# A change to a kernel

A Trainium2 kernel in raw Bass. Each change is traced through the code before it is run; then its result is given, and at the end why.

## The inputs

From the reference program:

~~~python
kernel_name = 'mk_gnn_preln_d4_gnn_r8_7b6047'
~~~

The reference program's inputs, by name, type and shape:

~~~text
x: float32 [6250, 128]
src: int32 [200000]
dst: int32 [200000]
edge_attr_20: float32 [200000, 20]
edge_type_64: int32 [200000]
edge_weight1: float32 [200000, 1]
L0_gnn_W1: float32 [128, 128]
L0_gnn_b1: float32 [128]
L0_gnn_W2: float32 [128, 128]
L0_gnn_b2: float32 [128]
L1_gnn_W_in: float32 [128, 128]
L1_gnn_W_f1: float32 [20, 128]
L1_gnn_b_f1: float32 [128]
L1_gnn_W_f2: float32 [128, 128]
L1_gnn_b_f2: float32 [128]
L1_gnn_W_o1: float32 [128, 128]
L1_gnn_b_o1: float32 [128]
L1_gnn_W_o2: float32 [128, 128]
L1_gnn_b_o2: float32 [128]
L2_gnn_Wl: float32 [128, 128]
L2_gnn_bl: float32 [128]
L2_gnn_Wr: float32 [128, 128]
L2_gnn_br: float32 [128]
L2_gnn_We: float32 [1, 128]
L2_gnn_att: float32 [128]
L2_gnn_bias_out: float32 [128]
L2_gnn_bn_gamma: float32 [128]
L2_gnn_bn_beta: float32 [128]
L3_gnn_rel_embed_weight: float32 [64, 128]
L3_gnn_W: float32 [128, 128]
~~~

## The kernel

This version passes the check below. Parts that the changes do not touch are left out, as marked.

~~~python
from contextlib import ExitStack
import concourse.bass as bass
from concourse import mybir
F32 = mybir.dt.float32
BF16 = mybir.dt.bfloat16
I32 = mybir.dt.int32
ALU = mybir.AluOpType
ACT = mybir.ActivationFunctionType
AX = mybir.AxisListType.X
P = 128
NODES = 6250
D = 128
EDGES = 200000
RBF = 20
NTYPE = 64
LOG2 = 0.6931471805599453
WIN = (NODES + P - 1) // P
WP = WIN + 1
LAST = NODES - (WIN - 1) * P
KG = 4
GE = KG * P
U = 4
NG = (EDGES // GE + 1 + WIN + U - 1) // U * U
# ... lines 24 to 26 left out
EP = P * J
FULL = EDGES // J
REST = EDGES - FULL * J
RW = 4
C_WT, C_SRC, C_DST, C_TYPE = 0, 1, 2, 3
TURNS = NG // (2 * U)
MW = 132
M_SRC, M_DST, M_TYPE = 128, 129, 130
NOWHERE = WP * P
BIG = 2.0 ** 100
LOW = -(2.0 ** 90)
FAR = float(1 << 22)
NL = NG + 5 * U
# ... lines 40 to 47 stand in the diff
        self.counts = {}
    def __call__(self, sem):
        return self.counts.get(sem.name, 0)
    def cleared(self, sems):
        for sem in sems:
            self.counts[sem.name] = 0
    def passed(self, n, *sems):
        for sem in sems:
            self.counts[sem.name] = self(sem) + n
def program(nc, x, src, dst, attr, etype, weight, W1, b1, W2, b2, W_in, W_f1, b_f1, W_f2, b_f2,
            W_o1, b_o1, W_o2, b_o2, Wl, bl, Wr, br, We, att, bias_out, bn_g, bn_b, rel, WT3, out):
    since = Since()
    top = ExitStack()
    def sb(stack, name, shape, dt=F32):
        return stack.enter_context(nc.sbuf_tensor(name, shape, dt))
    def pb(stack, name, shape, dt=F32):
        return stack.enter_context(nc.psum_tensor(name, shape, dt))
    def sem(name, stack=top):
        return stack.enter_context(nc.semaphore(name))
    def dram(name, shape, dt=F32):
        return nc.dram_tensor(name, shape, dt, kind="Internal").ap()
    with top:
        erec = dram("edge_records", [2 * EP, RW])
        eattr = dram("edge_attributes", [2 * EP, RBF])
        esrc = dram("edge_sources", [2 * EP, 1], I32)
        epos = dram("edge_positions", [2 * EP, 1], I32)
        tpos = dram("target_positions", [EP, 1], I32)
        mrec = dram("message_records", [EP, MW])
        table3 = dram("split_table", [WP * P, 3 * D], BF16)
# ... lines 77 to 84 stand in the diff
        ident = sb(top, "ident", [P, P])
        ident_b = sb(top, "ident_b", [P, P], BF16)
        apart_b = sb(top, "apart_b", [P, P], BF16)
        before = sb(top, "before", [P, P])
# ... lines 89 to 91 left out
        gbase = [sb(top, f"gbase{o}", [P, NL]) for o in range(2)]
# ... lines 93 to 99 left out
        rows = {}
# ... lines 101 to 108 left out
        part_id, part_i = sb(top, "part_id", [P, 2]), sb(top, "part_i", [P, 1], I32)
# ... lines 110 to 112 left out
        loaded, made, cast, chain, stored = (sem(n) for n in ("loaded", "made", "cast", "chain", "stored"))
# ... lines 114 to 119 left out
        with nc.Block() as block:
# ... lines 121 to 135 left out
            def _(pool):
                pool.iota(iota_i[:, :], pattern=[[1, P]], base=0, channel_multiplier=0).then_inc(made, 1)
                pool.iota(part_i[:, :], pattern=[[0, 1]], base=0, channel_multiplier=1).then_inc(made, 1)
                pool.memset(ident[:, :], 0.0).then_inc(made, 1)
                pool.memset(before[:, :], 1.0).then_inc(made, 1)
                pool.wait_ge(made, 4)
                pool.affine_select(out=ident[:, :], in_=ident[:, :], compare_op=ALU.not_equal, fill=1.0,
                                   base=0, pattern=[[-1, P]], channel_multiplier=1).then_inc(made, 1)
                pool.affine_select(out=before[:, :], in_=before[:, :], compare_op=ALU.is_ge, fill=0.0,
                                   base=-1, pattern=[[1, P]], channel_multiplier=-1).then_inc(made, 1)
            @block.vector
            def _(dve):
                dve.wait_ge(made, 6)
                nc.vector.tensor_copy(iota_b[:, :], iota_i[:, :]).then_inc(cast, 1)
                link(dve, nc.vector.tensor_copy(iota_f[:, :], iota_i[:, :]))
                nc.vector.tensor_scalar(half_less[:, :], iota_f[:, 0:WP + 1], -1.0, 0.5, ALU.mult, ALU.add).then_inc(cast, 1)
                nc.vector.tensor_copy(ident_b[:, :], ident[:, :]).then_inc(cast, 1)
                nc.vector.tensor_scalar(apart_b[:, :], ident[:, :], BIG, -BIG, ALU.mult, ALU.add).then_inc(cast, 1)
# ... lines 154 to 160 left out
                nc.vector.tensor_copy(part_id[:, 0:1], part_i[:, :])
                link(dve, nc.vector.tensor_scalar(part_i[:, :], part_i[:, :], NTYPE - 1, None, ALU.bitwise_and))
                link(dve, nc.vector.tensor_copy(part_id[:, 1:2], part_i[:, :]))
        k = Kit()
# ... lines 165 to 171 stand in the diff
        k.weights, k.rows, k.wide, k.w_f1, k.bf1, k.rel2, k.part_id = weights, rows, wide, w_f1, bf1, rel2, part_id
        k.banks = pb(top, "banks", [P, 8, 512])
        k.psum = [k.banks[:, i, :] for i in range(8)]
# ... lines 175 to 177 left out
        k.attr_copied = sem("attr_copied")
# ... lines 179 to 182 left out
        k.near = sb(top, "near", [P, WP, 3 * D], BF16)
        k.stat = [sb(top, f"stat{i}", [P, WIN]) for i in range(2)]
        k.top, k.stored, k.begun, k.loading = top, stored, sem("begun"), sem("loading")
        k.stage = {n: sem(n) for n in (
            "staged", "turned", "turned_sb", "multiplied", "epilogued", "bulk_act", "bulk_pe",
            "rel_ready", "onehot_ready", "onehot_turned", "onehotT_ready", "summed", "added",
            "attr_turned", "attrT_ready", "hidden_ready", "size_ready", "exps_ready", "logs_ready", "positive_ready",
# ... lines 190 to 199 stand in the diff
        layernorm_relu(k)
        publish(k, k.hs, True)
        segment_sums(k, 0)
# ... lines 203 to 240 left out
def pack_edges(k):
    nc, link, sem, sb = k.nc, k.link, k.sem, k.sb
# ... lines 243 to 284 left out
            def _(pool):
                ri = rec[:, :, :].bitcast(I32)
                for i, col in ((1, C_DST), (0, C_SRC), (2, C_TYPE)):
                    pool.wait_ge(end_in[i], 48)
                    nc.gpsimd.tensor_copy(ri[:, :, col], ends[i][:, :]).then_inc(packed, 1)
                pool.wait_ge(end_in[3], 48)
                nc.gpsimd.tensor_copy(rec[:, :, C_WT], e_wt[:, :]).then_inc(packed, 1)
            @block.scalar
            def _(act):
                act.wait_ge(windowed, 2)
                for w in range(WP + 1):
                    act.wait_ge(signed, w)
                    nc.scalar.activation(seen[1][:, :], win[1][:, :], ACT.Sign, bias=k.half_less[:, w:w + 1],
                                         accum_out=signs[:, w:w + 1]).then_inc(signed, 1)
            @block.tensor
            def _(pe):
                pe.wait_ge(windowed, 1)
                nc.tensor.matmul(k.psum[0][0:P - 1, 0:1], k.ident_b[:, 1:P], win[0][:, 0:1], start=True, stop=True)\
                    .then_inc(turned_up, 1)
                pe.wait_ge(found, 1)
                nc.tensor.matmul(k.psum[1][:, 0:2], k.ones[:, :], dropped[:, :], start=True, stop=True).then_inc(turned_up, 1)
                for o in range(2):
                    pe.wait_ge(counted, o + 1)
                    nc.tensor.matmul(k.psum[2 + o][:, 0:WP], k.ones[:, :], own_count[o][:, :], start=True, stop=True)\
                        .then_inc(turned_up, 1)
# ... lines 310 to 361 left out
            def _(pool):
                pool.iota(gi_i[:, :], pattern=[[1, KG]], base=0, channel_multiplier=KG).then_inc(numbered, 1)
# ... lines 364 to 419 left out
        earlier, attr_out = sem("earlier"), sem("attr_out")
# ... lines 421 to 425 left out
            def _(pe):
                nc.tensor.matmul(k.psum[0][:, 0:WP], k.before[:, :], own_count[0][:, :], start=True, stop=True).then_inc(earlier, 1)
# ... lines 428 to 495 left out
            def _(pe):
                nc.tensor.matmul(k.psum[0][:, 0:WP], k.before[:, :], own_count[1][:, :], start=True, stop=True).then_inc(earlier, 1)
            @block.vector
            def _(dve):
                link(dve, nc.vector.memset(k.src_id, -1.0))
                link(dve, nc.vector.memset(k.src_base, 0.0))
                nc.vector.tensor_copy(by_turn(k.src_id), k.iota_f[:, 0:WP])
                dve.wait_ge(earlier, 2)
                link(dve, nc.vector.scalar_tensor_tensor(by_turn(k.src_base), k.psum[0][:, 0:WP], -1.0, first[1][:, :],
                                                         ALU.add, ALU.add))
# ... lines 506 to 512 left out
        def _(dve):
            nc.vector.memset(xs[:, WIN - 1, :], 0.0).then_inc(zeroed, 1)
            dve.wait_ge(x_in, 1)
            link(dve, nc.vector.tensor_copy(k.valid[:, :], valid_i[:, :]))
            link(dve, nc.vector.tensor_scalar(k.valid[:, :], k.valid[:, :], float(LAST), None, ALU.is_lt))
            link(dve, nc.vector.memset(k.near[:, WIN, :], 0.0))
        @block.gpsimd
        def _(pool):
            pool.iota(valid_i[:, :], pattern=[[0, 1]], base=0, channel_multiplier=1).then_inc(x_in, 1)
        @block.sync
        def _(sp):
            sp.wait_ge(zeroed, 1)
            sp.wait_ge(x_in, 1)
            sp.dma_start(xs[:, 0:WIN - 1, :], k.x[0:(WIN - 1) * P, :].rearrange("(w p) d -> p w d", p=P)).then_inc(x_in, 16)
            sp.dma_start(xs[0:LAST, WIN - 1, :], k.x[(WIN - 1) * P:NODES, :]).then_inc(x_in, 16)
            sp.wait_ge(x_in, 33)
# ... lines 529 to 549 left out
        def _(act):
            act.wait_ge(by_act, b + 1)
            nc.scalar.activation(stat[1][:, :], stat[1][:, :], ACT.Sqrt).then_inc(by_act, 1)
# ... lines 553 to 557 left out
        def _(dve):
            parts = [k.near[:, 0:WIN, i * D:(i + 1) * D] for i in range(3)]
            split3(nc, lambda ins: k.link(dve, ins), *parts, t[:, :, :], k.acc[:, 0:WIN, 0:D])
# ... lines 561 to 568 left out
        def _(sp):
            if split:
                sp.dma_start(k.table3.rearrange("(w p) c -> p w c", p=P), k.near[:, :, :]).then_inc(out, 16)
                sp.wait_ge(out, b + 16)
            else:
                sp.dma_start(k.table[0:WIN * P, :].rearrange("(w p) c -> p w c", p=P), t[:, :, :]).then_inc(out, 16)
                sp.dma_start(k.table[WIN * P:WP * P, :], k.ones[:, :]).then_inc(out, 16)
                sp.wait_ge(out, b + 32)
    k.since.passed(16 if split else 32, out)
TILES = 7
def node_product(k, W, bias, src, dst, how, add=None):
# ... lines 580 to 629 left out
        def _(act):
            with act.Fori(0, turns) as i:
                act.wait_ge(turned, t + i + 1)
                nc.scalar.activation(k.staging_t[:, :], all_banks[:, 0:n], ACT.Copy).then_inc(turned_sb, 1)
# ... lines 634 to 644 left out
        def _(act):
            nc.scalar.activation(soft, hs[:, :, :], ACT.Abs).then_inc(by_act, 1)
            act.wait_ge(by_act, b + 1)
            nc.scalar.activation(soft, soft, ACT.Exp, scale=-1.0).then_inc(by_act, 1)
            act.wait_ge(by_act, b + 2)
            nc.scalar.activation(soft, soft, ACT.Ln, bias=1.0).then_inc(by_act, 1)
        @block.vector
        def _(dve):
            dve.wait_ge(by_act, b + 3)
            link(dve, nc.vector.tensor_scalar(hs[:, :, :], hs[:, :, :], 0.0, -LOG2, ALU.max, ALU.add))
            link(dve, nc.vector.tensor_tensor(hs[:, :, :], hs[:, :, :], soft, ALU.add))
    k.since.passed(3, by_act)
def clear(k):
    sems = [*k.stage.values(), *k.rows_in]
# ... lines 659 to 662 left out
        def _(dve):
            dve.sem_clear(range(nums[0], nums[-1] + 1))
    k.since.cleared(sems)
class Counts:
    def __init__(self, eng):
        self.eng, self.kept = eng, {}
    def turn(self):
# ... lines 670 to 678 left out
        self.sems = [k.stage[name] for name in leads]
        self.lead = dict(zip([sem.name for sem in self.sems], leads.values()))
        assert not any(k.since(sem) for sem in self.sems)
        k.since.passed(1, *self.sems)
    def start(self, eng, *sems):
        for sem in sems:
            eng.sem_inc(sem, CREDIT - self.lead[sem.name])
    def wait(self, eng, now, sem, g, a, behind=0):
        eng.wait_ge(sem, now(g, a - behind + 1 + CREDIT - self.lead[sem.name]))
def skewed(eng, *stages, counts=None, turn=U):
# ... lines 689 to 701 left out
def per_slot(since, sems, each, lead):
    for u, sem in enumerate(sems):
        since.passed(each * in_slot(u, lead), sem)
def window(eng, k, o, g):
    return bass.ds(eng.value_load(k.glist[o][0:1, 0, bass.ds(g, 1)], min_val=0, max_val=WIN), 1)
def first_edge(eng, k, o, g):
    return eng.value_load(k.glist[o][0:1, 1, bass.ds(g, 1)], min_val=0, max_val=EDGES + (EP if o == 0 else 0))
def segment_sums(k, o):
    nc, st = k.nc, k.stage
    rel_ready, onehot_ready, summed, added, kept = (st[x] for x in ("rel_ready", "onehot_ready", "summed", "added", "kept"))
# ... lines 712 to 731 stand in the diff
            unit = k.psum[3][:, 0:1]
            pos, pos_i = k.sb(own, "src_pos", [P, J]), k.sb(own, "src_pos_i", [P, J], I32)
            ranked, pos_ready, pos_out = k.sem("src_ranked", own), k.sem("src_pos_ready", own), k.sem("src_pos_out", own)
        with nc.Block() as block:
            @block.sync
            def _(sp):
# ... lines 738 to 766 stand in the diff
                        sp.dma_start(k.epos[half * EP:(half + 1) * EP, :].rearrange("(p j) a -> p (j a)", p=P), pos_i[:, :])\
                            .then_inc(pos_out, 16)
                    sp.wait_ge(pos_out, 32)
            if o == 0:
                @block.gpsimd
                def _(pool):
                    now = Counts(pool)
                    def gather(g, a):
                        u = a % U
                        pool.wait_ge(k.rows_in[u], now(g, s_row[u] + 16 * (a // U + 1), 16 // U))
                        pool.wait_ge(summed, now(g, s_sum + a + 1))
                        pool.sem_inc(k.begun, 1)
                        for q in range(KG):
                            pool.indirect_dma_start(
                                far[:, u, q, :], None, k.table3[:, :],
# ... lines 782 to 808 stand in the diff
                def one_hot(g, a):
# ... lines 810 to 823 stand in the diff
                    dve.wait_ge(summed, now(g, s_sum + U + a + 1))
                    dve.wait_ge(added, now(g, s_add + 2 + a))
                    dve.wait_ge(kept, now(g, s_kept + a + 1))
                    nc.vector.scalar_tensor_tensor(cur[:, u, :], cur[:, (u - 1) % U, :], k.gsame[o][:, bass.ds(g + a, 1)],
                                                   k.psum[a % 2][:, 0:D], ALU.mult, ALU.add).then_inc(added, 1)
                def rank(g, a):
                    w = bass.ds(g, 1)
                    id_col, base_col = k.src_id[:, w], k.src_base[:, w]
                    if a == 0:
                        nc.vector.tensor_scalar(mine[:, :], k.src_win[:, :], id_col, None, ALU.is_equal).then_inc(ranked, 2)
# ... lines 834 to 846 left out
                skewed(dve, (HOT, one_hot), (ADD, add), *(((0, lambda g, a: None if isinstance(g, int) else rank(g, a)),) if o == 0 else ()),
                       counts=now, turn=2 * U)
                if o == 0:
                    dve.wait_ge(ranked, NG)
                    nc.vector.tensor_copy(pos_i[:, :], pos[:, :]).then_inc(pos_ready, 1)
            @block.scalar
            def _(act):
                now = Counts(act)
                act.sem_inc(kept, U)
                def keep(g, a):
                    act.wait_ge(added, now(g, s_add + 2 + a + 1))
                    act.sem_inc(k.loading, 1)
                    act.wait_ge(kept, now(g, s_kept + U + a))
# ... lines 860 to 873 stand in the diff
                now = Counts(pe)
                def total(g, a):
                    u = a % U
                    pe.wait_ge(onehot_ready, now(g, s_hot + a + 1))
                    pe.wait_ge(added, now(g, s_add + a + 1))
                    if o == 0:
                        pe.wait_ge(k.pool_done[u], now(g, s_pool[u] + 16 * KG * (a // U + 1), 16 * KG // U))
                    for q in range(KG):
                        for part in range(3 if o == 0 else 1):
                            rhs = far[:, u, q, part * D:(part + 1) * D] if o == 0 else rows[:, u, q, 0:D]
# ... lines 884 to 906 stand in the diff
def filter_messages(k):
    nc, st = k.nc, k.stage
    ATTR, HIDDEN, POSITIVE, HOT, TURN, SOFT, FILTER, MESSAGE = 6, 5, 4, 4, 3, 2, 1, 0
    LOAD, SLOTS = 7, 2 * U
    stages = Stages(k, dict(
# ... lines 912 to 914 left out
    (attr_turned, attrT_ready, hidden_ready, size_ready, exps_ready, logs_ready, positive_ready, rel_ready, onehot_ready,
     onehot_turned, onehotT_ready, soft_ready, far_ready, filter_ready, off_ready, index_ready, biased, message_ready) = \
        stages.sems
    wait, start = stages.wait, stages.start
# ... lines 919 to 922 left out
    with ExitStack() as own:
        sb = lambda name, shape, dt=F32: k.sb(own, name, shape, dt)
        rows, pos = sb("f_rows", [P, SLOTS, KG, RW]), sb("f_pos", [P, SLOTS, KG], I32)
        attr = sb("f_attr", [P, SLOTS, KG, RBF])
        rows_in = [k.sem(f"f_rows_in{u}", own) for u in range(SLOTS)]
        rel, hot = sb("f_rel", [P, SLOTS, KG]), sb("f_hot", [P, U, KG, P], BF16)
        hot_t, attr_t = sb("f_hot_t", [P, U, GE], BF16), sb("f_attr_t", [RBF, 2, GE])
# ... lines 930 to 940 left out
        with nc.Block() as block:
            @block.sync
            def _(sp):
# ... lines 944 to 948 left out
                def load(g, a):
                    u = a % SLOTS
                    wait(sp, now, message_ready, g, a, SLOTS)
                    e0 = first_edge(sp, k, 0, g + a)
# ... lines 953 to 1084 left out
def near_rows(pe, k, o, g, ps, hot_t, ready, value, stop=True):
# ... lines 1086 to 1093 left out
def attention(k, layer):
    nc, st, o = k.nc, k.stage, layer
    HOT, TURN, SCORE, MAX, SUM, ADD = 5, 4, 3, 2, 1, 0
    NEAR = TURN if o == 0 else SCORE
    stages = Stages(k, dict(rel_ready=HOT, kinds_ready=HOT, onehot_ready=HOT, onehot_turned=TURN, onehotT_ready=TURN,
                            edge_term=NEAR, near_ready=NEAR, in1=SCORE, in2=SCORE, in3=SCORE, edge_dot=SCORE, scores=SCORE,
                            spread=MAX, group_max=MAX, exp_in=MAX, weighed=MAX, shrink=MAX, prob_turned=MAX, prob_ready=SUM,
                            summed=SUM, added=ADD))
    (rel_ready, kinds_ready, onehot_ready, onehot_turned, onehotT_ready, edge_term, near_ready, in1, in2, in3, edge_dot,
     scores, spread, group_max, exp_in, weighed, shrink, prob_turned, prob_ready, summed, added) = stages.sems
    wait, start = stages.wait, stages.start
# ... lines 1105 to 1107 left out
    width, key, other = (RW, C_DST, C_SRC) if o == 0 else (MW, M_SRC, M_DST)
    records = k.erec if o == 0 else k.mrec
    HW = P if o == 0 else P + NTYPE
    We, att = k.wide["We"][0], k.wide["att"][0]
    XW = D + 4
    with ExitStack() as own:
        sb = lambda name, shape, dt=F32: k.sb(own, f"{name}{o}", shape, dt)
        rows, rel, hide = sb("a_rows", [P, U, KG, width]), sb("a_rel", [P, U, KG]), sb("a_hide", [P, U, KG])
        kind = sb("a_kind", [P, U, KG])
        hot, hot_t = sb("a_hot", [P, U, KG, HW], BF16), sb("a_hot_t", [P, U, GE], BF16)
        kind_t = sb("a_kind_t", [NTYPE, 2, GE], BF16) if o else None
# ... lines 1119 to 1121 left out
        raw, score = sb("a_raw", [P, KG]), sb("a_score", [P, U, KG])
        gmax = sb("a_gmax", [P, 1])
        before, bounded, factor = sb("a_before", [P, U]), sb("a_bounded", [P, U]), sb("a_factor", [P, U])
# ... lines 1125 to 1127 left out
        near_ps, spread_ps, prob_ps, sum_ps = k.psum[1:3], k.psum[3:5], k.psum[5], k.psum[6:8]
        with nc.Block() as block:
# ... lines 1130 to 1273 left out
            def _(pe):
# ... lines 1275 to 1294 left out
                def sums(g, a):
# ... lines 1296 to 1302 left out
                def rows_near(g, a):
# ... lines 1304 to 1310 left out
                    wait(pe, now, onehotT_ready, g, a)
                    for q in range(KG):
                        cols = slice(q * P, (q + 1) * P)
# ... lines 1314 to 1319 left out
                    last.then_inc(near_ready, 1)
                def turn_prob(g, a):
                    b = a % 2
                    wait(pe, now, weighed, g, a)
# ... lines 1324 to 1326 left out
                skewed(pe, (MAX, spreads), *(((SUM, sums), (TURN, turn), (NEAR, rows_near)) if o == 0 else
                                             ((NEAR, rows_near), (SUM, sums), (TURN, turn))),
                       (MAX, turn_prob), counts=now, turn=2 * U)
    per_slot(k.since, k.rows_in, 16, LOADS)
# ... lines 1331 to 1349 stand in the diff
        gmax, before, factor = sb("gmax", [P, 1]), sb("before", [P, S]), sb("factor", [P, S])
# ... lines 1351 to 1370 stand in the diff
                    sp.wait_ge(kept, now(g, 16 * (S + a), 16))
                    sp.sem_inc(k.loading, 1)
                    w = window(sp, k, o, g + a)
# ... lines 1374 to 1393 stand in the diff
            def _(dve):
                now = Counts(dve)
                k.link(dve, nc.vector.memset(k.acc[:, :, :], 0.0))
                k.link(dve, nc.vector.memset(k.acc[:, :, D + 1:D + 2], -LOW))
# ... lines 1398 to 1413 stand in the diff
                    wait(dve, now, edge_term, g, a)
                    wait(dve, now, scores, g, a, 1)
                    for q in range(KG):
                        last = nc.vector.scalar_tensor_tensor(
                            work[:, q, :], near_ps[b][:, q * D:(q + 1) * D], 1.0, far[:, u, q, 0:D], ALU.mult, ALU.mult,
                            accum_out=raw[:, q:q + 1])
# ... lines 1420 to 1426 stand in the diff
                def running_max(g, a):
                    u, f = a % S, bass.ds(g + a, 1)
                    past = cur[:, (u - 1) % S, D + 1:D + 2]
                    wait(dve, now, exp_in, g, a, 1)
# ... lines 1431 to 1437 stand in the diff
                        .then_inc(exp_in, 1)
                def weigh(g, a):
                    u, b = a % S, a % 2
# ... lines 1441 to 1447 stand in the diff
                    u, b = a % S, a % 2
                    wait(dve, now, summed, g, a)
                    wait(dve, now, shrink, g, a)
# ... lines 1451 to 1461 stand in the diff
                    nc.scalar.activation(near_ps[b], near_ps[b], ACT.Tanh).then_inc(edge_term, 1)
                def exps(g, a):
                    u = a % S
                    wait(act, now, exp_in, g, a)
                    wait(act, now, prob_ready, g, a, S)
                    nc.scalar.activation(prob[:, u, :], score[:, u, :], ACT.Exp, bias=cur[:, u, D + 1:D + 2]).then_inc(weighed, 1)
# ... lines 1468 to 1478 stand in the diff
                    wait(pe, now, onehotT_ready, g, a)
                    wait(pe, now, scores, g, a, H)
                    for q in range(KG):
                        span = slice(q * P, (q + 1) * P)
                        for part in range(3):
                            nc.tensor.matmul(near_ps[b][:, span], hot_t[:, h, span], k.near[:, w, part * D:(part + 1) * D]
                                             .rearrange("p a d -> p (a d)"), start=part == 0, stop=False)
                        nc.tensor.matmul(near_ps[b][:, span], kind_t[:, h, span], k.rel2[:, 0:D], start=False, stop=False)
                        last = nc.tensor.matmul(near_ps[b][:, span], kind_t[0:NTYPE, h, span], k.rel2[0:NTYPE, D:2 * D],
                                                start=False, stop=True)
                    last.then_inc(near_ready, 1)
                def spreads(g, a):
# ... lines 1491 to 1497 stand in the diff
                    wait(pe, now, prob_ready, g, a)
                    wait(pe, now, added, g, a, 2)
                    for q in range(KG):
# ... lines 1501 to 1507 stand in the diff
    b, p = k.since(by_act), k.since(by_pe)
    full = [P, WIN, D]
    spread = lambda t: t.unsqueeze(1).to_broadcast(full)
    with ExitStack() as own:
        part, mean = k.sb(own, "bn_part", [P, D]), k.sb(own, "bn_mean", [P, D])
        scale = k.sb(own, "bn_scale", [P, D])
        with nc.Block() as block:
            @block.vector
            def _(dve):
# ... lines 1517 to 1521 left out
                nc.vector.tensor_tensor(hs[:, :, :], hs[:, :, :], spread(k.wide["bias_out"][0][:, :]), ALU.add).then_inc(by_act, 1)
# ... lines 1523 to 1541 left out
            def _(act):
                act.wait_ge(by_act, b + 1)
                nc.scalar.activation(hs[:, :, :], hs[:, :, :], ACT.Gelu).then_inc(by_act, 1)
                act.wait_ge(by_act, b + 3)
                nc.scalar.activation(scale[:, :], scale[:, :], ACT.Sqrt).then_inc(by_act, 1)
            @block.tensor
            def _(pe):
                for i in range(2):
                    pe.wait_ge(by_pe, p + 2 * i + 1)
                    nc.tensor.matmul(k.psum[0][:, 0:D], k.ones[:, :], part[:, :], start=True, stop=True).then_inc(by_pe, 1)
# ... lines 1552 to 1558 left out
        col, row, top = k.sb(own, "top_col", [P, 1]), k.sb(own, "top_row", [1, 1]), k.sb(own, "top_all", [P, 1])
# ... lines 1560 to 1578 left out
            def _(act):
                act.wait_ge(by_act, b + 1)
                nc.scalar.activation(stat[0][:, :], stat[0][:, :], ACT.Exp).then_inc(by_act, 1)
            @block.tensor
            def _(pe):
                pe.wait_ge(by_pe, p + 1)
                nc.tensor.transpose(k.psum[0][0:1, 0:P], col[:, :], k.ident[:, :]).then_inc(by_pe, 1)
                pe.wait_ge(by_pe, p + 3)
                nc.tensor.matmul(k.psum[1][:, 0:1], k.ones[0:1, :], row[:, :], start=True, stop=True).then_inc(by_pe, 1)
# ... lines 1588 to 1594 left out
        def _(sp):
            sp.dma_start(k.out[0:(WIN - 1) * P, :].rearrange("(w p) d -> p w d", p=P), k.xs[:, 0:WIN - 1, :]).then_inc(out, 16)
            sp.dma_start(k.out[(WIN - 1) * P:NODES, :], k.xs[0:LAST, WIN - 1, :]).then_inc(out, 16)
            sp.wait_ge(out, b + 32)
# ... lines 1599 to 1618 left out
~~~

## The check

Each version is built for the chip and then run in the instruction-level simulator with its race detector on. The run must end, and the outputs must be finite and agree with the reference within bounds. A version can fail by a data race, a semaphore race, a deadlock, NaN or inf, wrong values, a read of memory that it has not written, or a refusal by the build. The simulator fills memory that was never written with NaN and refuses most reads of bytes that still belong to an earlier tile.

## Change 1, to the kernel above

~~~diff
--- before.py
+++ after.py
@@ -40,8 +40,6 @@
 ATTR_PARTS = [slice(i * EDGES // 8, (i + 1) * EDGES // 8) for i in range(8)]
 LOADS = 6
 CREDIT = 16
-COLS, COL_DST, COL_HIDE, COL_REL, COL_KIND = 16, 0, 4, 8, 12
-NS = NG + 4 * U
 GP = NL // KG
 class Since:
     def __init__(self):
@@ -77,8 +75,6 @@
         table = dram("node_table", [WP * P, D])
         lists = dram("group_lists", [2, 2, NL], I32)
         bases = dram("group_bases", [2, NL])
-        skeys = dram("source_keys", [NS, 2 * GE], BF16)
-        scols = dram("source_columns", [NS * P, COLS])
         iota_b = sb(top, "iota_b", [P, P], BF16)
         iota_i = sb(top, "iota_i", [P, P], I32)
         iota_f, half_less = sb(top, "iota_f", [P, P]), sb(top, "half_less", [P, WP + 1])
@@ -165,7 +161,7 @@
         k.nc, k.since, k.link, k.chain, k.linked, k.sem, k.sb, k.pb = nc, since, link, chain, linked, sem, sb, pb
         k.x, k.out = x, out
         k.src, k.dst, k.attr, k.etype, k.weight = src, dst, attr, etype, weight
-        k.erec, k.eattr, k.esrc, k.epos, k.tpos, k.mrec, k.table3, k.table, k.lists, k.bases, k.skeys, k.scols = erec, eattr, esrc, epos, tpos, mrec, table3, table, lists, bases, skeys, scols
+        k.erec, k.eattr, k.esrc, k.epos, k.tpos, k.mrec, k.table3, k.table, k.lists, k.bases = erec, eattr, esrc, epos, tpos, mrec, table3, table, lists, bases
         k.iota_b, k.iota_f, k.half_less, k.ident, k.ident_b, k.apart_b = iota_b, iota_f, half_less, ident, ident_b, apart_b
         k.before, k.ones, k.ones_b, k.glist, k.gbase = before, ones, ones_b, glist, gbase
         k.gsame, k.gfresh = gsame, gfresh
@@ -190,10 +186,9 @@
             "soft_ready", "off_ready",
             "filter_ready", "far_ready", "biased", "message_ready", "index_ready",
             "edge_term", "near_ready", "in1", "in2", "in3", "edge_dot", "scores", "spread", "group_max", "kinds_ready", "kept",
-            "keys_taken", "masked", "noted", "hidden", "keys_turned", "keys_ready",
+            "cols_ready", "keys_spread", "keys_taken", "masked",
             "exp_in", "weighed", "shrink", "prob_turned", "prob_ready")}
         k.rows_in = [sem(f"rows_in{u}") for u in range(U)]
-        k.keys_out = [sem(f"keys_out{u}") for u in range(U)]
         k.loads_in, k.gathered = ([sem(f"{n}{u}") for u in range(2 * U)] for n in ("loads_in", "gathered"))
         k.pool_done = [sem(f"pool_done{u}") for u in range(U)]
         load_nodes(k)
@@ -712,20 +707,14 @@
     width, key = (RW, C_DST) if o == 0 else (MW, M_SRC)
     records = k.erec if o == 0 else k.mrec
     s_rel, s_hot, s_sum, s_add, s_kept = (k.since(x) for x in (rel_ready, onehot_ready, summed, added, kept))
-    s_stored = k.since(k.stored)
     s_row, s_pool = [k.since(x) for x in k.rows_in], [k.since(x) for x in k.pool_done]
-    LOAD, HOT, SUM, ADD = (3 if o else 1), 1, 0, 0
+    LOAD, HOT, SUM, ADD = 1, 1, 0, 0
     with ExitStack() as own:
         rows = k.sb(own, f"sum_rows{o}", [P, U, KG, width])
         rel = k.sb(own, f"sum_rel{o}", [P, U, KG])
         hot = k.sb(own, f"sum_hot{o}", [P, U, KG, P], BF16 if o == 0 else F32)
         far = k.sb(own, "sum_far", [P, U, KG, 3 * D], BF16) if o == 0 else None
         cur = k.sb(own, f"sum_cur{o}", [P, U, D])
-        noted, hidden, keys_turned, keys_ready = (st[x] for x in ("noted", "hidden", "keys_turned", "keys_ready"))
-        if o:
-            scol, skey = k.sb(own, "sum_cols", [P, U, COLS]), k.sb(own, "sum_keys", [2 * KG, U, P], BF16)
-            none = k.sb(own, "sum_none", [P, COLS])
-            assert not any(k.since(x) for x in (noted, hidden, keys_turned, keys_ready, *k.keys_out))
         if o == 0:
             mine = k.sb(own, "src_mine", [P, J], BF16)
             ranks = k.banks[:, 4:8, :].rearrange("p b c -> p (b c)")[:, 0:J]
@@ -738,29 +727,11 @@
                 now = Counts(sp)
                 def load(g, a):
                     sp.wait_ge(summed, now(g, s_sum + a + 1))
-                    if o:
-                        sp.wait_ge(noted, now(g, a + 1))
                     e0 = first_edge(sp, k, o, g + a)
                     sp.dma_start(rows[:, a % U, :, :].rearrange("p q c -> p (q c)"),
                                  records[bass.ds(e0, GE), :].rearrange("(p q) c -> p (q c)", q=KG))\
                         .then_inc(k.rows_in[a % U], 16)
-                def store(g, a):
-                    u, n = a % U, g + a
-                    sp.wait_ge(keys_ready, now(g, 2 + a + 1))
-                    sp.dma_start(k.scols[bass.ds(n * P, P), :], scol[:, u, :]).then_inc(k.keys_out[u], 16)
-                    sp.dma_start(k.skeys[bass.ds(n, 1), :].rearrange("a (r e) -> (a r) e", e=P), skey[:, u, :]).then_inc(k.keys_out[u], 16)
-                if o:
-                    for u in range(U):
-                        sp.sem_inc(k.keys_out[u], 32)
-                    sp.wait_ge(hidden, 1)
-                    for n in range(NG, NS):
-                        sp.dma_start(k.scols[n * P:(n + 1) * P, :], none[:, :]).then_inc(k.stored, 16)
-                        sp.dma_start(k.skeys[n, :].rearrange("(p q) -> p q", p=P), none[:, 0:KG].bitcast(BF16)).then_inc(k.stored, 16)
-                    sp.wait_ge(k.stored, s_stored + 32 * (NS - NG))
-                skewed(sp, (LOAD, load), *(((SUM, store),) if o else ()), counts=now, turn=2 * U)
-                if o:
-                    for u in range(U):
-                        sp.wait_ge(k.keys_out[u], 32 * (1 + NG // U))
+                skewed(sp, (LOAD, load), counts=now, turn=2 * U)
                 if o == 0:
                     sp.wait_ge(pos_ready, 1)
                     for half in range(2):
@@ -782,27 +753,8 @@
                                 bass.IndirectOffsetOnAxis(ap=rows[:, u, q, C_SRC:C_SRC + 1].bitcast(I32), axis=0))\
                                 .then_inc(k.pool_done[u], 16)
                     skewed(pool, (SUM, gather), counts=now, turn=2 * U)
-            else:
-                @block.gpsimd
-                def _(pool):
-                    now = Counts(pool)
-                    pool.sem_inc(noted, U)
-                    def note(g, a):
-                        u = a % U
-                        pool.wait_ge(k.rows_in[u], now(g, s_row[u] + 16 * (a // U + 1), 16 // U))
-                        pool.wait_ge(k.keys_out[u], now(g, 32 * (a // U + 1), 32 // U))
-                        pool.sem_inc(k.begun, 1)
-                        nc.gpsimd.tensor_copy(scol[:, u, COL_DST:COL_DST + KG].bitcast(I32), rows[:, u, :, M_DST].bitcast(I32))
-                        nc.gpsimd.tensor_copy(scol[:, u, COL_KIND:COL_KIND + KG], rows[:, u, :, M_TYPE].bitcast(I32)).then_inc(noted, 1)
-                        pool.wait_ge(rel_ready, now(g, s_rel + a + 1))
-                        pool.sem_inc(k.begun, 1)
-                        nc.gpsimd.tensor_scalar(scol[:, u, COL_HIDE:COL_HIDE + KG], scol[:, u, COL_REL:COL_REL + KG], float(P), -BIG,
-                                                ALU.is_ge, ALU.mult).then_inc(hidden, 1)
-                    skewed(pool, (SUM, note), counts=now, turn=2 * U)
             @block.vector
             def _(dve):
-                if o:
-                    nc.vector.memset(none[:, :], 0.0).then_inc(hidden, 1)
                 nc.vector.memset(cur[:, :, :], 0.0)
                 nc.vector.memset(k.acc[:, :, :], 0.0).then_inc(added, 2)
                 now = Counts(dve)
@@ -810,14 +762,11 @@
                     u = a % U
                     dve.wait_ge(k.rows_in[u], now(g, s_row[u] + 16 * (a // U + 1), 16 // U))
                     dve.wait_ge(summed, now(g, s_sum + a + 1))
-                    if o:
-                        dve.wait_ge(k.keys_out[u], now(g, 32 * (a // U + 1), 32 // U))
-                    near = scol[:, u, COL_REL:COL_REL + KG] if o else rel[:, u, :]
-                    nc.vector.tensor_scalar(near, rows[:, u, :, key].bitcast(I32), k.gbase[o][:, bass.ds(g + a, 1)],
+                    nc.vector.tensor_scalar(rel[:, u, :], rows[:, u, :, key].bitcast(I32), k.gbase[o][:, bass.ds(g + a, 1)],
                                             None, ALU.subtract).then_inc(rel_ready, 1)
                     dve.wait_ge(rel_ready, now(g, s_rel + a + 1))
                     for q in range(KG):
-                        last = nc.vector.tensor_scalar(hot[:, u, q, :], k.iota_b[:, :], near[:, q:q + 1], None, ALU.is_equal)
+                        last = nc.vector.tensor_scalar(hot[:, u, q, :], k.iota_b[:, :], rel[:, u, q:q + 1], None, ALU.is_equal)
                     last.then_inc(onehot_ready, 1)
                 def add(g, a):
                     u = a % U
@@ -860,14 +809,7 @@
                     act.sem_inc(k.loading, 1)
                     w = window(act, k, o, g + a)
                     nc.scalar.activation(k.acc[:, w, 0:D], cur[:, a % U, :].unsqueeze(1), ACT.Copy).then_inc(kept, 1)
-                if o:
-                    act.sem_inc(keys_ready, 2)
-                def take_keys(g, a):
-                    u = a % U
-                    act.wait_ge(keys_turned, now(g, a + 1))
-                    act.wait_ge(k.keys_out[u], now(g, 32 * (a // U + 1), 32 // U))
-                    nc.scalar.activation(skey[:, u, :], k.psum[2 + a % 2][0:2 * KG, 0:P], ACT.Copy).then_inc(keys_ready, 1)
-                skewed(act, (ADD, keep), *(((SUM, take_keys),) if o else ()), counts=now, turn=2 * U)
+                skewed(act, (ADD, keep), counts=now, turn=2 * U)
             @block.tensor
             def _(pe):
                 pe.sem_inc(summed, U)
@@ -884,23 +826,10 @@
                             last = nc.tensor.matmul(k.psum[a % 2][:, 0:D], hot[:, u, q, :], rhs,
                                                     start=q == 0 and part == 0, stop=q == KG - 1 and part == (2 if o == 0 else 0))
                     last.then_inc(summed, 1)
-                    if o:
-                        pe.wait_ge(noted, now(g, U + a + 1))
-                        pe.wait_ge(hidden, now(g, 1 + a + 1))
-                        pe.wait_ge(keys_ready, now(g, a + 1))
-                        nc.tensor.transpose(k.psum[2 + a % 2][0:2 * KG, 0:P], scol[:, u, COL_REL:COL_REL + 2 * KG], k.ident[:, :])\
-                            .then_inc(keys_turned, 1)
                 skewed(pe, (SUM, total), counts=now, turn=2 * U)
     k.since.passed(NG + HOT, rel_ready, onehot_ready)
     k.since.passed(NG + U, summed, kept)
     k.since.passed(NG + 2, added)
-    if o:
-        k.since.passed(NG + U, noted)
-        k.since.passed(NG + 1, hidden)
-        k.since.passed(NG, keys_turned)
-        k.since.passed(NG + 2, keys_ready)
-        k.since.passed(32 * (NG // U + 1), *k.keys_out)
-        k.since.passed(32 * (NS - NG), k.stored)
     per_slot(k.since, k.rows_in, 16, LOAD)
     if o == 0:
         per_slot(k.since, k.pool_done, 16 * KG, 0)
@@ -1331,19 +1260,20 @@
     per_slot(k.since, k.pool_done, 16 * KG, TURN)
 def relation(k):
     nc, o = k.nc, 1
-    LOAD, GATHER, HOT, NEAR, SCORE, MAX, WEIGH, ADD = 7, 6, 5, 4, 3, 2, 1, 0
+    LOAD, GATHER, COLS, HOT, NEAR, SCORE, MAX, WEIGH, ADD = 7, 6, 6, 5, 4, 3, 2, 1, 0
     S, H = 2 * U, 4
-    stages = Stages(k, dict(keys_taken=HOT, onehotT_ready=HOT, near_ready=NEAR, edge_term=NEAR, edge_dot=SCORE, masked=SCORE, scores=SCORE,
+    stages = Stages(k, dict(cols_ready=COLS, keys_spread=COLS, keys_taken=COLS, onehotT_ready=HOT, near_ready=NEAR, edge_term=NEAR, edge_dot=SCORE, masked=SCORE, scores=SCORE,
                             spread=MAX, group_max=MAX, exp_in=MAX, weighed=MAX, shrink=MAX, prob_ready=WEIGH, summed=WEIGH,
                             added=ADD))
-    (keys_taken, onehotT_ready, near_ready, edge_term, edge_dot, masked, scores, spread, group_max, exp_in, weighed, shrink, prob_ready,
-     summed, added) = stages.sems
+    (cols_ready, keys_spread, keys_taken, onehotT_ready, near_ready, edge_term, edge_dot, masked, scores, spread, group_max, exp_in,
+     weighed, shrink, prob_ready, summed, added) = stages.sems
     wait, start = stages.wait, stages.start
     kept = k.stage["kept"]
     XW = D + 4
     with ExitStack() as own:
         sb = lambda name, shape, dt=F32: k.sb(own, "r_" + name, shape, dt)
-        keys, cols = sb("keys", [P, H, 2 * GE], BF16), sb("cols", [P, S, COLS])
+        rows, keys = sb("rows", [P, S, KG, MW - M_SRC], I32), sb("keys", [P, 2, 2, GE], BF16)
+        rel, hide, kind = sb("rel", [P, S, KG]), sb("hide", [P, S, KG]), sb("kind", [P, S, KG])
         hot_t, kind_t = sb("hot_t", [P, H, GE], BF16), sb("kind_t", [P, H, GE], BF16)
         far = sb("far", [P, S, KG, XW])
         work, raw, score, peak = sb("work", [P, KG, D]), sb("raw", [P, KG]), sb("score", [P, S, KG]), sb("peak", [P, S])
@@ -1351,20 +1281,22 @@
         prob, share = sb("prob", [P, S, KG]), sb("share", [P, 2, KG, P])
         cur = sb("cur", [P, S, XW])
         loads_in, gathered = k.loads_in, k.gathered
-        near_ps, sum_ps, peak_ps = k.psum[0:4], k.psum[4:6], k.psum[6:8]
-        def slot_count(now, g, a, each, n):
-            return now(g, each * (a // n + 1), each // n)
+        near_ps, sum_ps, key_ps = k.psum[0:4], k.psum[4:6], k.banks[:, 6:8, :]
+        peak_ps = [ps[:, 2 * P:3 * P] for ps in k.psum[4:6]]
+        top_half = lambda col: col.bitcast(BF16)[:, 1:2].to_broadcast([P, P])
+        s_load = [k.since(x) for x in loads_in]
+        def slot_count(now, g, a, each, n, base=0):
+            return now(g, base + each * (a // n + 1), each // n)
         with nc.Block() as block:
             @block.sync
             def _(sp):
                 now = Counts(sp)
                 sp.sem_inc(kept, 16 * S)
                 def load(g, a):
-                    wait(sp, now, keys_taken, g, a, H)
                     wait(sp, now, prob_ready, g, a, S)
-                    n = g + a
-                    sp.dma_start(keys[:, a % H, :], k.skeys[bass.ds(n, 1), :].broadcast_to([P, 2 * GE])).then_inc(loads_in[a % S], 16)
-                    sp.dma_start(cols[:, a % S, :], k.scols[bass.ds(n * P, P), :]).then_inc(loads_in[a % S], 16)
+                    e0 = first_edge(sp, k, o, g + a)
+                    sp.dma_start(rows[:, a % S, :, :], k.mrec[bass.ds(e0, GE), M_SRC:MW].bitcast(I32).rearrange("(p q) c -> p q c", q=KG))\
+                        .then_inc(loads_in[a % S], 16)
                 def keep(g, a):
                     wait(sp, now, added, g, a)
                     sp.sem_inc(k.loading, 1)
@@ -1374,20 +1306,20 @@
                     sp.dma_start(k.acc[:, w, 0:D + 2], cur[:, a % S, 0:D + 2].unsqueeze(1)).then_inc(kept, 16)
                 skewed(sp, (LOAD, load), (ADD, keep), counts=now, turn=S)
                 for u in range(S):
-                    sp.wait_ge(loads_in[u], len(range(u, NG + LOAD, S)) * 32)
+                    sp.wait_ge(loads_in[u], s_load[u] + len(range(u, NG + LOAD, S)) * 16)
                 sp.wait_ge(kept, 16 * (S + NG))
             @block.gpsimd
             def _(pool):
                 now = Counts(pool)
                 def gather(g, a):
                     u = a % S
-                    pool.wait_ge(loads_in[u], slot_count(now, g, a, 32, S))
+                    pool.wait_ge(loads_in[u], slot_count(now, g, a, 16, S, s_load[u]))
                     wait(pool, now, summed, g, a, S)
                     pool.sem_inc(k.begun, 1)
                     for q in range(KG):
                         pool.indirect_dma_start(
                             far[:, u, q, 0:D], None, k.table[:, :],
-                            bass.IndirectOffsetOnAxis(ap=cols[:, u, COL_DST + q:COL_DST + q + 1].bitcast(I32), axis=0))\
+                            bass.IndirectOffsetOnAxis(ap=rows[:, u, q, M_DST - M_SRC:M_DST - M_SRC + 1], axis=0))\
                             .then_inc(gathered[u], 16)
                 skewed(pool, (GATHER, gather), counts=now, turn=S)
             @block.vector
@@ -1398,16 +1330,21 @@
                 k.link(dve, nc.vector.memset(cur[:, :, :], 0.0))
                 k.link(dve, nc.vector.memset(cur[:, :, D + 1:D + 2], -LOW))
                 k.link(dve, nc.vector.memset(far[:, :, :, :], 1.0))
-                start(dve, keys_taken, onehotT_ready, edge_dot, masked, scores, group_max, exp_in, prob_ready, added)
+                start(dve, cols_ready, onehotT_ready, edge_dot, masked, scores, group_max, exp_in, prob_ready, added)
+                def columns(g, a):
+                    u = a % S
+                    dve.wait_ge(loads_in[u], slot_count(now, g, a, 16, S, s_load[u]))
+                    nc.vector.tensor_scalar(rel[:, u, :], rows[:, u, :, 0], k.gbase[o][:, bass.ds(g + a, 1)], None, ALU.subtract)
+                    nc.vector.tensor_copy(kind[:, u, :], rows[:, u, :, M_TYPE - M_SRC]).then_inc(cols_ready, 1)
+                    wait(dve, now, cols_ready, g, a)
+                    nc.vector.tensor_scalar(hide[:, u, :], rel[:, u, :], float(P), -BIG, ALU.is_ge, ALU.mult)
                 def one_hots(g, a):
-                    h = a % H
-                    dve.wait_ge(loads_in[a % S], slot_count(now, g, a, 32, S))
+                    h, b = a % H, a % 2
+                    wait(dve, now, keys_taken, g, a)
                     wait(dve, now, near_ready, g, a, H)
-                    nc.vector.tensor_scalar(hot_t[:, h, :], keys[:, h, 0:GE], k.part_id[:, 0:1], None, ALU.is_equal)
-                    nc.vector.tensor_scalar(kind_t[:, h, :], keys[:, h, GE:], k.part_id[:, 1:2], None, ALU.is_equal)\
+                    nc.vector.tensor_scalar(hot_t[:, h, :], keys[:, b, 0, :], k.part_id[:, 0:1], None, ALU.is_equal)
+                    nc.vector.tensor_scalar(kind_t[:, h, :], keys[:, b, 1, :], k.part_id[:, 1:2], None, ALU.is_equal)\
                         .then_inc(onehotT_ready, 1)
-                    wait(dve, now, onehotT_ready, g, a)
-                    dve.sem_inc(keys_taken, 1)
                 def score_edges(g, a):
                     u, b = a % S, a % H
                     dve.wait_ge(gathered[u], slot_count(now, g, a, 16 * KG, S))
@@ -1420,7 +1357,7 @@
                     last.then_inc(edge_dot, 1)
                     wait(dve, now, edge_dot, g, a)
                     wait(dve, now, weighed, g, a, S)
-                    nc.vector.tensor_tensor(score[:, u, :], raw[:, :], cols[:, u, COL_HIDE:COL_HIDE + KG], ALU.add).then_inc(masked, 1)
+                    nc.vector.tensor_tensor(score[:, u, :], raw[:, :], hide[:, u, :], ALU.add).then_inc(masked, 1)
                     wait(dve, now, masked, g, a)
                     wait(dve, now, spread, g, a, S)
                     nc.vector.tensor_reduce(peak[:, u:u + 1], score[:, u, :], AX, ALU.max).then_inc(scores, 1)
@@ -1431,7 +1368,7 @@
                     wait(dve, now, shrink, g, a, S)
                     nc.vector.tensor_scalar(before[:, u:u + 1], past, k.gfresh[o][:, f], None, ALU.add)
                     wait(dve, now, spread, g, a)
-                    nc.vector.tensor_reduce(gmax[:, :], peak_ps[a % 2][:, 0:P], AX, ALU.max).then_inc(group_max, 1)
+                    nc.vector.tensor_reduce(gmax[:, :], peak_ps[a % 2], AX, ALU.max).then_inc(group_max, 1)
                     dve.wait_ge(kept, now(g, 16 * (a + 1), 16))
                     wait(dve, now, group_max, g, a)
                     nc.vector.scalar_tensor_tensor(cur[:, u, D + 1:D + 2], gmax[:, :], -1.0, past, ALU.mult, ALU.min)\
@@ -1441,7 +1378,7 @@
                     wait(dve, now, weighed, g, a)
                     wait(dve, now, summed, g, a, 2)
                     for q in range(KG):
-                        last = nc.vector.tensor_scalar(share[:, b, q, :], k.iota_b[:, :], cols[:, u, COL_REL + q:COL_REL + q + 1],
+                        last = nc.vector.tensor_scalar(share[:, b, q, :], k.iota_b[:, :], rel[:, u, q:q + 1],
                                                        prob[:, u, q:q + 1], ALU.is_equal, ALU.mult)
                     last.then_inc(prob_ready, 1)
                 def add(g, a):
@@ -1451,11 +1388,16 @@
                     wait(dve, now, added, g, a, 1)
                     nc.vector.scalar_tensor_tensor(cur[:, u, 0:D + 1], cur[:, (u - 1) % S, 0:D + 1], factor[:, u:u + 1],
                                                    sum_ps[b][:, 0:D + 1], ALU.mult, ALU.add).then_inc(added, 1)
-                skewed(dve, (HOT, one_hots), (ADD, add), (WEIGH, weigh), (SCORE, score_edges), (MAX, running_max), counts=now, turn=S)
+                skewed(dve, (HOT, one_hots), (ADD, add), (WEIGH, weigh), (SCORE, score_edges), (MAX, running_max), (COLS, columns),
+                       counts=now, turn=S)
             @block.scalar
             def _(act):
                 now = Counts(act)
-                start(act, edge_term, weighed, shrink)
+                start(act, keys_taken, edge_term, weighed, shrink)
+                def take_keys(g, a):
+                    wait(act, now, keys_spread, g, a)
+                    wait(act, now, onehotT_ready, g, a, 2)
+                    nc.scalar.activation(keys[:, a % 2, :, :], key_ps, ACT.Copy).then_inc(keys_taken, 1)
                 def terms(g, a):
                     b = a % H
                     wait(act, now, near_ready, g, a)
@@ -1468,11 +1410,20 @@
                     wait(act, now, added, g, a, S)
                     nc.scalar.activation(factor[:, u:u + 1], before[:, u:u + 1], ACT.Exp, scale=-1.0,
                                          bias=cur[:, u, D + 1:D + 2]).then_inc(shrink, 1)
-                skewed(act, (MAX, exps), (NEAR, terms), counts=now, turn=S)
+                skewed(act, (MAX, exps), (NEAR, terms), (COLS, take_keys), counts=now, turn=S)
             @block.tensor
             def _(pe):
                 now = Counts(pe)
-                start(pe, near_ready, spread, summed)
+                start(pe, keys_spread, near_ready, spread, summed)
+                def spread_keys(g, a):
+                    u = a % S
+                    wait(pe, now, cols_ready, g, a)
+                    wait(pe, now, keys_taken, g, a, 1)
+                    for i, col in enumerate((rel, kind)):
+                        for q in range(KG):
+                            last = nc.tensor.matmul(key_ps[:, i, q * P:(q + 1) * P], top_half(col[:, u, q:q + 1]), k.ident_b[:, :],
+                                                    start=True, stop=True)
+                    last.then_inc(keys_spread, 1)
                 def near(g, a):
                     h, b = a % H, a % H
                     w = window(pe, k, o, g + a)
@@ -1491,7 +1442,7 @@
                     u = a % S
                     wait(pe, now, scores, g, a)
                     wait(pe, now, group_max, g, a, 2)
-                    nc.tensor.matmul(peak_ps[a % 2][:, 0:P], peak[:, u:u + 1].to_broadcast([P, P]), k.ident[:, :],
+                    nc.tensor.matmul(peak_ps[a % 2], peak[:, u:u + 1].to_broadcast([P, P]), k.ident[:, :],
                                      start=True, stop=True).then_inc(spread, 1)
                 def sums(g, a):
                     u, b = a % S, a % 2
@@ -1501,7 +1452,7 @@
                         last = nc.tensor.matmul(sum_ps[b][:, 0:D + 1], share[:, b, q, :], far[:, u, q, 0:D + 1],
                                                 start=q == 0, stop=q == KG - 1)
                     last.then_inc(summed, 1)
-                skewed(pe, (MAX, spreads), (NEAR, near), (WEIGH, sums), counts=now, turn=S)
+                skewed(pe, (MAX, spreads), (NEAR, near), (WEIGH, sums), (COLS, spread_keys), counts=now, turn=S)
 def gat_output(k):
     nc, link, hs, acc, stat = k.nc, k.link, k.hs, k.acc, k.stat
     by_act, by_pe = k.stage["bulk_act"], k.stage["bulk_pe"]
~~~

### Trace

1. The hunks, in order.
- Constants and setup: `COLS`, `NS`, `skeys`, `scols` and their `k.` fields go.
- Stage names: `noted`, `hidden`, `keys_turned` and `keys_ready` go, `cols_ready` and `keys_spread` come, and the `keys_out` semaphores go.
- `segment_sums`: `LOAD` becomes 1 for both layers. The o=1 store, note, key transpose and key copy go, with their waits and `passed` lines. `near` becomes `rel`.
- `relation`, buffers: a `COLS` stage with lead 6; `rows` [P,8,4,4] I32; `keys` [P,2,2,512] BF16; `rel`, `hide` and `kind`.
- `relation`, PSUM: `key_ps` is banks 6 and 7, and `peak_ps` moves to columns 256:384 of banks 4 and 5.
- SP: one 16-count load per group. Pool: gather offsets come from `rows`.
- DVE: `columns` is new, and `one_hots`, the mask and `weigh` read new sources. ACT: `take_keys`. PE: `spread_keys`.

2. Removed names. Do reads of `scol`, `skey`, `none`, `skeys` or `scols` remain? The printed after-lines use `rel[:, u, q:q + 1]` in both places that had `near[:, q:q + 1]` or `cols[:, u, COL_REL + q:COL_REL + q + 1]`. `clear` covers `k.stage.values()` and `rows_in`, so `keys_out` was never in it. No orphan appears in the printed lines.

3. `segment_sums(1)`. With `s_sum` = 0 and `pe.sem_inc(summed, U)`, the load of group 0 waits for 1 and that of group 4 waits for 5, which is `total(0)`. `rel` slot 0 is rewritten by group 4 after `summed` >= 5. PE waits on `onehot_ready` before reading `hot`. The removed waits guarded only `scol` and `skey`. This hunk closes.

4. Load and layout. `k.mrec[bass.ds(e0, GE), M_SRC:MW]` is 512 rows of 4 words, viewed as p, q, c = 128, 4, 4. The destination slot is [128,4,4], the same shape. Column 131 was inside the full-width load before. Rows slot 0 is refilled for group 8 after `prob_ready(0)`. `prob_ready(0)` follows `score_edges(0)`, which waited for `gathered[0]`, hence for Pool's read of the offsets. `columns(0)` is earlier on DVE. The load count is base + 16 on the first trip and + 32 on the second for a slot, which `slot_count(..., 16, S, s_load[u])` states. The final SP wait uses the same base and 16.

5. Values of the spread keys. `top_half` takes bf16 element 1 of an fp32 word, its high half. Does truncation alter a match? Integers 0 to 127 need at most 7 significant bits and are exact. A value of 128 or above truncates to at least 128, and a negative integer stays at or below -1. The product of `col` broadcast to 128 columns with `ident_b` gives `col[n]` on every output partition. For q=3 it lands in columns 384:512 of one bank. The order q*128+p is the order in which the removed transpose and store produced the keys. Both operands are BF16 in SBUF, and the output is fp32 in PSUM.

6. Semaphores of the key stages. `cols_ready`, `keys_spread` and `keys_taken` have lead 6, so they start at 10. `spread_keys(0)` waits for `cols_ready` >= 11 and for `keys_taken` >= 10, already met. `take_keys(0)` waits for `keys_spread` >= 11 and `onehotT_ready` >= 0-2+1+11 = 10, met. `take_keys(2)` waits for 12, which is `one_hots(0)` finished, so `keys` slot 0 is free. `spread_keys(1)` waits for 11, the ACT read of banks 6 and 7 finished. These banks are ordered both ways.

7. Can the new stage close a cycle? With the listed stage orders taken as the order within a step, DVE step t runs `one_hots(t+5)`, `add(t)`, `weigh(t+1)`, `score_edges(t+3)`, `running_max(t+2)`, `columns(t+6)`. `one_hots(t+5)` needs PE and ACT step t-1. PE's step t-1 needs `prob_ready(t)`, from DVE step t-1, and `cols_ready(t+5)`, also t-1. ACT's needs `exp_in(t+1)`, from t-1. Every dependency points back, so no cycle forms. The body of `skewed` is left out.

8. DVE reads and reuse. `cols_ready` is on the `kind` copy after the `rel` write, and DVE waits for it before `hide` reads `rel`. `hide` is read three steps later, after many waits on later DVE work. `rel` and `kind` slots are rewritten eight groups later, after `keys_taken` has shown that PE's read ended.

9. The space sum shrinks: `keys` goes from 8 KiB to 4 KiB per partition. `cols` (512 bytes) is replaced by 512 bytes of `rows` and 384 bytes of `rel`, `hide` and `kind`.

10. Banks 4 and 5. `sum_ps[b][:, 0:D + 1]` covers columns 0:129 and `peak_ps` columns 256:384, so bytes are disjoint. PE's own start flags cause no harm: the four sum matmuls run together, with no peak matmul among them. The Trainium skill's PSUM page says a TensorE write and a VectorE read in one bank and quadrant collide even at disjoint columns. Which pair meets? Take t=10. `add(10)` reads bank 4 on DVE. `spreads(12)` writes bank 4+12%2 = 4 on PE.

11. What orders that pair? `spreads(12)` waits `scores(12)`, issued by DVE in step 9, and `group_max` for group 10, from step 8. Both precede `add(10)` in step 10, so the peak write does not wait for the read. In the other direction, `add(10)` waits `summed(10)`, PE step 9, and `shrink(10)`; `spreads(12)` is the first PE item of step 10. The DVE instruction just ahead, `one_hots(15)`, waits `keys_taken(15)`, which needs `spread_keys(15)`, the last PE item of step 9. So both may start right after that item. The `added` wait with distance 2 stands in `sums(12)`, which comes after `spreads(12)`.

12. Other pairs there: `running_max(12)` reads bank 4. `sums(12)` waits for `prob_ready(12)`, after that read on DVE, and `spreads(14)` waits for `group_max(12)`. `sums(11)` uses bank 5. Only the pair of step 11 is open, and it recurs for each group. Before the change peaks had banks 6 and 7 to themselves.

13. Weighing. Values, counts, slots and space all close. The unordered PE write and DVE read in one bank holds on every schedule as a missing order, though the bytes differ. The forecast is a PSUM bank conflict; doubt remains on whether the detector judges disjoint columns by bank.

Verdict before the run: it fails with a data race (chance of passing: 40 in 100).

### Result

The version failed with a data race.

~~~text
PsumBankConflict: PSUM bank conflict (core 0): DVE READ(banks) and the earlier PE WRITE(banks) both use PSUM bank 4, partitions 0-31, and nothing orders them: the earlier instruction is PE instruction #32066 and engine DVE is only synchronized with PE instructions through #32065.
Prior Instruction I-10183 :  PE Matmult wait:S[group_max]>=R[PE_tmp_10180] out=[dt.float32@banks_set+2304:[[4096, 128], [1, 128]]] in=[dt.float32@ident_set:[[128, 128], [1, 128]], dt.float32@r_peak_set+2:[[8, 128], [0, 128]]] start_tensor_calc=True stop_tensor_calc=True tile_size=(128, 128) tile_position=(0, 0)  update:S[spread]++1
Current Instruction I-9298 : DVE TensorScalarPtr wait:S[added]>=R[DVE_tmp_9285] out=[dt.float32@r_cur_set:[[1056, 128], [1, 129]]] in=[dt.float32@r_cur_set+924:[[1056, 128], [1, 129]], dt.float32@r_factor_set:[[8, 128], [1, 1]], dt.float32@banks_set+2048:[[4096, 128], [1, 129]]] op0=AluOpType.mult reverse0=False op1=AluOpType.add reverse1=False apply_transpose=False is_tensor_scalar_addr=False is_scalar_tensor_tensor=True is_tensor_tensor_scan=False negate_second_output=False  update:S[added]++1
~~~

## Trying a fix

Steps 10 and 11 found it: PE #32066, the peak matmul of `spreads`, writes bank 4 while DVE's `add`, ordered only after #32065, reads `sum_ps` there. The moved `peak_ps` lacks a wait on `added` two groups back; before `spreads` it covers both banks.

~~~diff
--- before.py
+++ after.py
@@ -1443,4 +1443,5 @@
                     wait(pe, now, scores, g, a)
                     wait(pe, now, group_max, g, a, 2)
+                    wait(pe, now, added, g, a, 2)
                     nc.tensor.matmul(peak_ps[a % 2], peak[:, u:u + 1].to_broadcast([P, P]), k.ident[:, :],
                                      start=True, stop=True).then_inc(spread, 1)
~~~

`spreads(12)` now starts after `add(10)`, and likewise in bank 5. The new risk is a cycle: `add(t)` precedes `running_max(t+2)` on DVE and needs `summed(t)` from PE step t-1 and `shrink(t)`, so the wait closes none. For group 0 it asks for 15 against a start of 16. No space changes. What remains is a later fault in key spreading or in the left-out body of `skewed`. Chance of passing: 84 in 100.

The patched version passed the check.

The patch cures the fault: the run passed, though the patched version was not run on a chip. It confirms that one wait orders both shared banks and that no later fault was hidden. It gives up the overlap of `spreads(t+2)` with `add(t)`, and the same wait in `sums` becomes redundant. The forecast's no-cycle argument guesses at the order inside `skewed`, whose body is left out; the run supports it.

## Why change 1 failed

The rule, from the message and the Trainium skill's PSUM page, goes by bank and 32-partition quadrant, not by column. Before the change the peaks had banks 6 and 7 to themselves. The page measured a TensorE write against a VectorE read at disjoint columns as `PSUM_COLLISION` with wrong reads, so an overlap in time could give wrong values on a chip. This kernel was not run there.

The trace in hindsight. Steps 10 and 11 decided it. They named the kind of pair reported, `add(t)` and `spreads(t+2)`, and the point where DVE's knowledge of PE ends. The message has slots 0 and 2 (`r_cur_set+924` is the past slot 7, `r_peak_set+2` is peak slot 2), where the trace took groups 10 and 12.

Step 3 is false in "The removed waits guarded only `scol` and `skey`". The wait on `noted` in `load` also kept `rows` from being refilled under Pool's `note`, and the `keys_ready` wait on PE guarded `k.psum[2 + a % 2]`. Those accesses went with the block, so no fault follows.

Step 7 is too strong in "Every dependency points back": `running_max(t+2)` waits for `spreads(t+2)` of PE's same step, and `sums(t+1)` waits for `weigh(t+1)` of DVE's same step. Others do too: `exps(t+2)` waits for `running_max(t+2)`, `terms(t+4)` for `near(t+4)`, `spread_keys(t+6)` for `columns(t+6)`, and `take_keys(t+6)` for `spread_keys(t+6)`. In the assumed order these waits close no cycle. The repair adds another wait within a step, `spreads(t+2)` on `add(t)`, and `add(t)` stands before `running_max(t+2)` on DVE.

The failed run settles step 13's doubt: the detector judges by bank even at disjoint columns. Steps 7 and 11 assumed the order inside `skewed`, whose body is left out; #32065 and #32066 agree with it. The failed run alone does not settle the absence of a deadlock. The patched version ended with one more wait than the failing one, so the waits of change 1 close no cycle either.

To carry over. When a change packs a second PSUM buffer into unused columns of an occupied bank, check each access of one buffer against each access of the other by a different engine, in the same bank and 32-partition quadrant, for an order in either direction. Reads against reads count too, since by the PSUM page they collide as well, and disjoint columns do not separate them.
